# A change to a kernel

A Trainium2 kernel in raw Bass. Each change is traced through the code before it is run; then its result is given, and at the end why.

## The inputs

From the reference program:

~~~python
kernel_name = 'mk_conv_preact_d2_conv_nhwc128_1a0757'
~~~

The reference program's inputs, by name, type and shape:

~~~text
x: float32 [16, 128, 128, 128]
L0_conv_w_qkv: float32 [128, 384]
L0_conv_w_out: float32 [128, 128]
L0_conv_b_out: float32 [128]
L0_conv_g_ln: float32 [1, 1, 1, 128]
L0_conv_b_ln: float32 [1, 1, 1, 128]
L1_conv_A_kernel: float32 [128, 7, 7]
L1_conv_B_kernel: float32 [128, 7, 7]
L1_conv_gate_A_kernel: float32 [128, 7, 7]
L1_conv_gate_B_kernel: float32 [128, 7, 7]
L1_conv_W_out: float32 [128, 128]
L1_conv_b_out: float32 [128]
~~~

## The kernel

This version passes the check below. Parts that the changes do not touch are left out, as marked.

~~~python
from contextlib import ExitStack
import numpy as np
import concourse.bass as bass
from concourse import mybir
F32 = mybir.dt.float32
BF16 = mybir.dt.bfloat16
ALU = mybir.AluOpType
ACT = mybir.ActivationFunctionType
AX = mybir.AxisListType
P = 128
IMGS, HT, WD, C = 16, 128, 128, 128
N = HT * WD
HEADS, DH = 4, 32
GROUP = 4
GN_EPS, LN_EPS, H_EPS = 1e-5, 1e-5, 1e-6
KS = 7
TAPS = KS * KS
STEPS = 8
EXP_MAX = 30.0
A_FREE = 1.0 - 0.5 ** STEPS
TPC = 8
CT = TPC * P
NCH = N // CT
ROWS_CH = CT // WD
STAT_T = 16
STAT_CH = N // (STAT_T * P)
STAT_RING = 4
BR, BC_ = 16, 8
NP_, NQ = HT // BR, WD // BC_
PADL = 3
QUADS = [(0, 0, 0, 0), (0, 1, 0, 2), (1, 0, 10, 0), (1, 1, 10, 2)]
QSIZE = [(BR - r0) * (BC_ - c0) for _, _, r0, c0 in QUADS]
QBASE = [0, 4 * QSIZE[0], 0, 4 * QSIZE[2]]
WIDE = 4 * (QSIZE[0] + QSIZE[1])
NARROW = 4 * (QSIZE[2] + QSIZE[3])
NARROW_K = 6 * BC_
CB = 4
NBLK = C // CB
TC = 2
TRING = 4
GCH = 16
NGRP = C // GCH
BPG = GCH // CB
ZI, ZJ = 2 * BR + 5, 2 * BC_ + 5
# ... lines 45 to 52 left out
def build(nc, x, w_qkv, w_out0, b_out0, g_ln, b_ln, kB, kGB, kA, kGA, w_out1, b_out1,
          ident_d, group_d, head_d, sel_d, out):
    x1_d = nc.dram_tensor("x1_scratch", (IMGS, NQ + 1, HT, BC_, C), F32).ap()
    wide_d = nc.dram_tensor("toeplitz_wide", (C // TC, P, TC * WIDE), BF16).ap()
    narrow_d = nc.dram_tensor("toeplitz_narrow", (C // TC, NARROW_K, TC * NARROW), BF16).ap()
    norm_d = nc.dram_tensor("norm_rows", (IMGS, 2, C), F32).ap()
    with ExitStack() as whole:
        def keep(name, shape, dt=F32):
            return whole.enter_context(nc.sbuf_tensor(name, shape, dt))
# ... lines 62 to 68 left out
        sums2 = keep("sums2", [P, 2, IMGS])
        corner = keep("corner", [P, KS, KS, IMGS])
        setup(nc, x, kB, kGB, ident_d, group_d, sel_d, b_ln, wide_d, narrow_d,
              ident, group, bln_col, scale1, shift1)
        layer0(nc, x, w_qkv, w_out0, b_out0, g_ln, head_d, x1_d, ident, scale1, shift1, sums2)
        corner_block(nc, kA, kGA, x1_d, norm_d, ident, group, bln_col, sums2, scale2, shift2, corner)
        layer1(nc, w_out1, b_out1, b_ln, x1_d, wide_d, narrow_d, norm_d, ident, corner, out)
class Tally:
    def __init__(self, eng, sem):
        self.eng, self.sem, self.n = eng, sem, 0
    def then(self, ins):
        ins.then_inc(self.sem, 1)
        self.n += 1
        self.eng.wait_ge(self.sem, self.n)
def setup(nc, x, kB, kGB, ident_d, group_d, sel_d, b_ln, wide_d, narrow_d,
          ident, group, bln_col, scale1, shift1):
    NB = BR * 2 + 6 * 2
    BANKS = 4
    TPG = GCH // TC
    with ExitStack() as ctx:
        sb = lambda n, s, d=F32: ctx.enter_context(nc.sbuf_tensor(n, s, d))
        ps = lambda n, s, d=F32: ctx.enter_context(nc.psum_tensor(n, s, d))
        sem = lambda n: ctx.enter_context(nc.semaphore(n))
# ... lines 92 to 127 left out
        NCONST = 6
        HALF = STAT_T * C // 2
# ... lines 130 to 142 left out
        def _(sp):
            sp.wait_ge(s_dve, 1)
            for dst, src in ((ident[:], ident_d), (group[:], group_d), (self32[:], sel_d),
                             (taps[0:TAPS, 0, :], kB), (taps[0:TAPS, 1, :], kGB), (bln_col[:], b_ln)):
                sp.dma_start(dst, src).then_inc(s_const, 16)
            with sp.Fori(0, NGRP) as g:
                for k in range(BANKS):
                    sp.wait_ge(s_tfree[k], (g + 1) * (NB // BANKS))
                for b in range(TPG):
                    sp.dma_start(wide_d[g * TPG + b].rearrange("p (c e) -> p c e", c=TC),
                                 table[:, b * TC:(b + 1) * TC, 0:WIDE]).then_inc(s_tstored, 16)
                    sp.dma_start(narrow_d[g * TPG + b].rearrange("p (c e) -> p c e", c=TC),
                                 table[0:NARROW_K, b * TC:(b + 1) * TC, WIDE:WIDE + NARROW]
                                 ).then_inc(s_tstored, 16)
            sp.wait_ge(s_tstored, NGRP * TPG * 32)
            def load(img, n):
                src = x[img].rearrange("(n p t) c -> n p (t c)", p=P, t=STAT_T)[n]
                sp.dma_start(xs[:, n % STAT_RING, :], src).then_inc(s_x[n % STAT_RING], 16)
            def slot_free(img, n):
                for s in (s_sq, s_xdve, s_xpool):
                    sp.wait_ge(s, img * STAT_CH + n + 1)
            for n in range(STAT_RING):
                load(0, n)
            with sp.Fori(0, IMGS - 1) as img:
                for n in range(STAT_CH):
                    slot_free(img, n)
                    load(img + (n + STAT_RING) // STAT_CH, (n + STAT_RING) % STAT_CH)
            for n in range(STAT_CH - STAT_RING):
                slot_free(IMGS - 1, n)
                load(IMGS - 1, n + STAT_RING)
        @block.gpsimd
        def _(pool):
            with pool.Fori(0, IMGS) as img:
                for n in range(STAT_CH):
                    pool.wait_ge(s_x[n % STAT_RING], 16 * (img * (STAT_CH // STAT_RING) + n // STAT_RING + 1))
                    src = xs[:, n % STAT_RING, 0:HALF]
                    if n == 1:
                        pool.wait_ge(s_red, img)
                        nc.gpsimd.tensor_tensor(accx[:, 0:HALF], xs[:, 0, 0:HALF], src, ALU.add).then_inc(s_xpool, 2)
                    elif n > 1:
                        pool.wait_ge(s_xpool, img * STAT_CH + n)
                        nc.gpsimd.tensor_tensor(accx[:, 0:HALF], accx[:, 0:HALF], src, ALU.add).then_inc(s_xpool, 1)
            nc.gpsimd.memset(half[:], -0.5).then_inc(s_pow, 1)
            pool.wait_ge(s_pow, 1)
            pool.wait_ge(s_stat, 2)
            nc.gpsimd.tensor_tensor(scale1[:], var[:], half[:], ALU.pow).then_inc(s_pow, 1)
        @block.tensor
        def _(pe):
            pe.wait_ge(s_ready, 1)
            with pe.Fori(0, NGRP) as g:
                for j, (q, dp, dq, r, c0, off) in enumerate(rows):
                    k = j % BANKS
                    pe.wait_ge(s_tfree[k], g * (NB // BANKS) + j // BANKS)
                    i0 = 21 - (r + 6 - BR * dp)
                    for s in range(c0, BC_):
                        j0 = 13 - (s + 6 - BC_ * dq)
                        mm = nc.tensor.matmul(
                            psT[k][:, (s - c0) * 4 * GCH:(s - c0 + 1) * 4 * GCH],
                            sel[:, j0, i0:i0 + BR, :].rearrange("t i j -> t (i j)"), tap_hl[:, :, bass.ds(g * GCH, GCH)],
                            start=True, stop=True)
                    mm.then_inc(s_trow, 1)
            with pe.Fori(0, IMGS) as img:
                pe.wait_ge(s_red, img + 1)
                pe.wait_ge(s_sums, img)
                for a in range(2):
                    mm = nc.tensor.matmul(psS[a][:, 0:1], red[:, a, :], ones[:], start=True, stop=True)
                mm.then_inc(s_summed, 1)
            pe.wait_ge(s_sums, IMGS)
            nc.tensor.matmul(psG[:, 0:2 * IMGS], group[:], sums[:].rearrange("p a b -> p (a b)"),
                             start=True, stop=True).then_inc(s_group, 1)
        @block.scalar
        def _(act):
            with act.Fori(0, NGRP) as g:
                for j in range(1, NB, 2):
                    act.wait_ge(s_trow, g * NB + j + 1)
                    if j == 1:
                        act.wait_ge(s_tstored, g * (TPG * 32))
                    evac(nc.scalar.copy, j, j % BANKS).then_inc(s_tfree[j % BANKS], 1)
            with act.Fori(0, IMGS) as img:
                for n in range(STAT_CH):
                    k = n % STAT_RING
                    act.wait_ge(s_x[k], 16 * (img * (STAT_CH // STAT_RING) + n // STAT_RING + 1))
                    if n == 0:
                        act.wait_ge(s_red, img)
                        dst = accs[:]
                    else:
                        act.wait_ge(s_accs, img * (STAT_CH - 1) + max(n - 2, 0))
                        dst = sq[:, n % 2, :]
                    nc.scalar.activation(dst, xs[:, k, :], ACT.Square).then_inc(s_sq, 1)
        @block.vector
        def _(dve):
            t = Tally(dve, s_dve)
            t.then(nc.vector.memset(taps[:], 0.0))
            t.then(nc.vector.memset(ones[:], 1.0))
            dve.wait_ge(s_const, 16 * NCONST)
            for j0 in range(14):
                t.then(nc.vector.tensor_copy(sel[:, j0], self32[:].rearrange("t (a b) -> t a b", b=ZJ)[:, :, j0:j0 + BC_]))
            t.then(nc.vector.tensor_scalar(taps[:, 0, :], taps[:, 0, :], 0.5, None, ALU.mult))
            t.then(nc.vector.tensor_copy(tap_hl[:, 0:2, :], taps[:]))
            nc.vector.tensor_tensor(tap_hl[:, 2:4, :], taps[:], tap_hl[:, 0:2, :],
                                    ALU.subtract).then_inc(s_ready, 1)
            with dve.Fori(0, NGRP) as g:
                for j in range(0, NB, 2):
                    dve.wait_ge(s_trow, g * NB + j + 1)
                    if j == 0:
                        dve.wait_ge(s_tstored, g * (TPG * 32))
                    evac(nc.vector.tensor_copy, j, j % BANKS).then_inc(s_tfree[j % BANKS], 1)
            with dve.Fori(0, IMGS) as img:
                for n in range(STAT_CH):
                    dve.wait_ge(s_x[n % STAT_RING], 16 * (img * (STAT_CH // STAT_RING) + n // STAT_RING + 1))
                    src = xs[:, n % STAT_RING, HALF:]
                    if n == 0:
                        ins = nc.vector.tensor_copy(accx[:, HALF:], src)
                    else:
                        dve.wait_ge(s_xdve, img * STAT_CH + n)
                        ins = nc.vector.tensor_tensor(accx[:, HALF:], accx[:, HALF:], src, ALU.add)
                    ins.then_inc(s_xdve, 1)
                    if n:
                        dve.wait_ge(s_sq, img * STAT_CH + n + 1)
                        dve.wait_ge(s_accs, img * (STAT_CH - 1) + n - 1)
                        nc.vector.tensor_tensor(accs[:], accs[:], sq[:, n % 2, :], ALU.add).then_inc(s_accs, 1)
                dve.wait_ge(s_xdve, (img + 1) * STAT_CH)
                dve.wait_ge(s_xpool, (img + 1) * STAT_CH)
                dve.wait_ge(s_accs, (img + 1) * (STAT_CH - 1))
                dve.wait_ge(s_summed, img)
                nc.vector.tensor_reduce(red[:, 0, :], accx[:].rearrange("p (t c) -> p c t", c=C), AX.X, ALU.add)
                nc.vector.tensor_reduce(red[:, 1, :], accs[:].rearrange("p (t c) -> p c t", c=C), AX.X, ALU.add
                                        ).then_inc(s_red, 1)
                dve.wait_ge(s_summed, img + 1)
                nc.vector.tensor_copy(sums[:, 0, bass.ds(img, 1)], psS[0][:, 0:1])
                nc.vector.tensor_copy(sums[:, 1, bass.ds(img, 1)], psS[1][:, 0:1]).then_inc(s_sums, 1)
            dve.wait_ge(s_group, 1)
            norm_scale(nc, dve, t, psG, stat, var, s_stat)
            dve.wait_ge(s_pow, 2)
            t.then(nc.vector.scalar_tensor_tensor(shift1[:], stat[:, 0, :], -1.0, scale1[:],
                                                  ALU.mult, ALU.mult))
def norm_scale(nc, dve, t, psG, stat, var, s_stat):
    t.then(nc.vector.tensor_copy(stat[:].rearrange("p a b -> p (a b)"), psG[:, 0:2 * IMGS]))
    t.then(nc.vector.tensor_tensor(var[:], stat[:, 0, :], stat[:, 0, :], ALU.mult))
    ins = nc.vector.tensor_tensor(var[:], stat[:, 1, :], var[:], ALU.subtract)
    ins.then_inc(s_stat, 1)
# ... lines 284 to 286 left out
def layer0(nc, x, w_qkv, w_out0, b_out0, g_ln, head_d, x1_d, ident, scale1, shift1, sums2):
    with ExitStack() as ctx:
        sb = lambda n, s, d=F32: ctx.enter_context(nc.sbuf_tensor(n, s, d))
        ps = lambda n, s, d=F32: ctx.enter_context(nc.psum_tensor(n, s, d))
        sem = lambda n: ctx.enter_context(nc.semaphore(n))
        X = [sb(f"X{n}", [P, TPC, C]) for n in range(NCH)]
# ... lines 293 to 316 left out
        M = sb("M", [P, 2, C])
# ... lines 318 to 374 left out
        NCONST = 5
        ACUT = TPC * 3 // 4
        B_SLOTS, C_SLOTS = NCH + 2, NCH + 7
# ... lines 378 to 388 left out
        SEQ = seq
        def x_chunk(img, n):
            return x[img].rearrange("(n p t) c -> n p t c", p=P, t=TPC)[n]
        @block.sync
        def _(sp):
            for dst, src in ((wqkv[:], w_qkv), (head[:], head_d), (wo[:, 0, :], w_out0),
                             (brow[:, 0, :], b_out0.partition_broadcast(P)),
                             (grow[:], g_ln.partition_broadcast(P))):
                sp.dma_start(dst, src).then_inc(s_const, 16)
            for n in range(NCH):
                sp.dma_start(X[n][:], x_chunk(0, n)).then_inc(s_x[n], 16)
            def reload(img, n):
                sp.wait_ge(s_store[n], 48 * (img + 1))
                sp.wait_ge(s_sqx, img * NCH + n + 1)
                sp.wait_ge(s_accx, img * NCH + n + 1)
                sp.wait_ge(s_accx_dve, img * NCH + n + 1)
                sp.dma_start(X[n][:], x_chunk(img + 1, n)).then_inc(s_x[n], 16)
            def image(img, last):
                for n in range(NCH):
                    sp.wait_ge(s_x1, img * NCH + n + 1)
                    rows = x1_d[img, :, ROWS_CH * n:ROWS_CH * (n + 1)].rearrange("q h j c -> h q (j c)")
                    flat = X[n][:].rearrange("p t c -> p (t c)")
                    cut = (TPC - PADL) * C
                    sp.dma_start(rows[:, 0:NQ, PADL * C:], flat[:, 0:cut]).then_inc(s_store[n], 16)
                    sp.dma_start(rows[:, 1:NQ + 1, 0:PADL * C], flat[:, cut:]).then_inc(s_store[n], 16)
                    sp.dma_start(rows[:, 0, 0:PADL * C], flat[15:P:16, cut:]).then_inc(s_store[n], 16)
                    if not last and n >= 4:
                        reload(img, n - 4)
                if not last:
                    for n in range(NCH - 4, NCH):
                        reload(img, n)
            with sp.Fori(0, IMGS - 1) as img:
                image(img, False)
            image(IMGS - 1, True)
            for n in range(NCH):
                sp.wait_ge(s_store[n], 48 * IMGS)
# ... lines 425 to 433 left out
            def turn_x(img, n, phase):
                pe.wait_ge(s_x[n], 16 * img + 16)
                fill_psx(img, lambda t: X[n][:, t, :], seqT[(phase, n)])
# ... lines 437 to 471 left out
            def turn_q(img, n):
                pe.wait_ge(s_qn, img * NCH + n + 1)
                fill_psx(img, lambda t: q[n % 3][:, t, :], seqQ[n])
# ... lines 475 to 520 left out
        def _(act):
            def norm_out(img, n, phase, g):
                act.wait_ge(psx_ready, img * SEQ + seqT[(phase, n)] + 1)
                act.wait_ge(psk_ready, img * 2 * NCH + max(g - 1, 0))
                nc.scalar.activation(gT[n % 2][:], psX[:], ACT.Identity, bias=norm[:, 1:2],
                                     scale=norm[:, 0:1]).then_inc(psx_drained, 1)
            def exp_k(img, n):
                act.wait_ge(s_nmax, img * NCH + n + 1)
                act.wait_ge(et_ready, img * NCH + max(n - 1, 0))
                nc.scalar.activation(ekT[n % 2][:], psK[:], ACT.Exp, bias=nmax[:, n + 1:n + 2],
                                     accum_out=ksum_c[:, n:n + 1]).then_inc(k_exped, 1)
                nc.scalar.activation(corr[:, n:n + 1], nmax[:, n:n + 1], ACT.Exp, bias=nmax[:, n + 1:n + 2],
                                     scale=-1.0).then_inc(s_corr, 1)
            with act.Fori(0, IMGS) as img:
                act.wait_ge(s_norm, img + 1)
                for n in range(B_SLOTS):
                    if n < NCH:
                        norm_out(img, n, "k", n)
                    if 0 <= n - 1 < NCH:
                        exp_k(img, n - 1)
                act.wait_ge(s_m, img * 7 + 3)
                nc.scalar.activation(ctxg[:], psW[:, 0:P], ACT.Identity, bias=norm[:, 1:2],
                                     scale=norm[:, 0:1]).then_inc(s_m, 1)
                for n in range(C_SLOTS):
                    if 0 <= n - 4 < NCH:
                        act.wait_ge(o_ready, img * NCH + n - 4 + 1)
                        act.wait_ge(s_vsum, img * NCH + n - 4)
                        nc.scalar.activation(sqo[:], psW[:].rearrange("p (t a c) -> p t a c", t=TPC, a=2)[:, :, 0, :],
                                             ACT.Square).then_inc(s_sqo, 1)
                        act.wait_ge(s_x1, img * NCH + max(n - 4 - 1, 0))
                        nc.scalar.copy(y[(n - 4) % 2][:], psW[:].rearrange("p (t a c) -> p t a c", t=TPC, a=2)[:, :, 1, :]
                                       ).then_inc(s_yraw, 1)
                    if 0 <= n - 3 < NCH:
                        act.wait_ge(psx_ready, img * SEQ + seqQ[n - 3] + 1)
                        act.wait_ge(o_ready, img * NCH + n - 3)
                        nc.scalar.copy(qT[:], psX[:]).then_inc(psx_drained, 1)
                    if n < NCH:
                        norm_out(img, n, "q", NCH + n)
                    if 0 <= n - 1 < NCH:
                        act.wait_ge(q_subbed, img * NCH + n - 1 + 1)
                        nc.scalar.activation(q[(n - 1) % 3][:], q[(n - 1) % 3][:], ACT.Exp).then_inc(s_qexp, 1)
                    if 0 <= n - 5 < NCH:
                        act.wait_ge(s_x1, img * NCH + n - 5 + 1)
                        if n - 5 == 0:
                            act.wait_ge(s_red, img)
                            dst = accs
                        else:
                            act.wait_ge(s_accs, img * (NCH - 1) + max(n - 5 - 2, 0))
                            dst = sqx[(n - 5) % 2]
                        nc.scalar.activation(dst[:], X[n - 5][:], ACT.Square).then_inc(s_sqx, 1)
        @block.vector
        def _(dve):
# ... lines 573 to 579 left out
            t.then(nc.vector.tensor_reduce(mean_w[:, 1:2], brow[:, 0, :], AX.X, ALU.add))
            t.then(nc.vector.tensor_scalar(mean_w[:], mean_w[:], 1.0 / C, None, ALU.mult))
            for src, i, f in ((wo, 0, 1.0), (brow, 1, 1.0 / HEADS)):
                ins = nc.vector.tensor_scalar(src[:, 0, :], src[:, 0, :], mean_w[:, i:i + 1], f,
                                              ALU.subtract, ALU.mult)
                ins.then_inc(s_centred, 1)
            dve.wait_ge(s_centred, 2)
            t.then(nc.vector.tensor_scalar(grow[:], grow[:], float(np.sqrt(C)), None, ALU.mult))
            t.then(nc.vector.tensor_tensor(wo[:, 1, :], wo[:, 0, :], grow[:], ALU.mult))
            t.then(nc.vector.tensor_tensor(brow[:, 1, :], brow[:, 0, :], grow[:], ALU.mult))
            def max_k(img, n):
                dve.wait_ge(psk_ready, img * 2 * NCH + n + 1)
# ... lines 592 to 596 left out
            def copy_ek(img, n):
                dve.wait_ge(et_ready, img * NCH + n + 1)
                dve.wait_ge(ctx_done, img * NCH + max(n - 1, 0))
                nc.vector.tensor_copy(ek[n % 2][:].rearrange("p t c -> p (t c)"), psW[:, 0:CT]).then_inc(ek_ready, 1)
            def add_up(img, n):
# ... lines 602 to 604 left out
                nc.vector.scalar_tensor_tensor(ksum[:, n + 1:n + 2], ksum[:, n:n + 1], corr[:, n:n + 1],
                                               ksum_c[:, n:n + 1], ALU.mult, ALU.add)
                nc.vector.scalar_tensor_tensor(
                    acc[:], acc[:], corr[:, n:n + 1], psW[:, CT + 512 * (n % 2):CT + 512 * (n % 2) + C],
                    ALU.mult, ALU.add).then_inc(acc_done, 1)
            with dve.Fori(0, IMGS) as img:
                nc.vector.tensor_copy(norm[:, 0:1], scale1[:, bass.ds(img, 1)])
                nc.vector.tensor_copy(norm[:, 1:2], shift1[:, bass.ds(img, 1)]).then_inc(s_norm, 1)
                for n in range(B_SLOTS):
                    if 0 <= n - 1 < NCH:
# ... lines 615 to 621 left out
                dve.wait_ge(s_m, img * 7 + 1)
                nc.vector.tensor_scalar(accn[:], acc[:], rk[:], None, ALU.mult).then_inc(s_m, 1)
                dve.wait_ge(s_m, img * 7 + 5)
                nc.vector.tensor_tensor(ctxT[:], psW[:, 512:512 + P], head[:], ALU.mult).then_inc(s_m, 1)
                dve.wait_ge(s_m, img * 7 + 7)
                nc.vector.tensor_tensor(M[:].rearrange("p a c -> p (a c)"), psW[:, 1024:1024 + 2 * C],
                                        brow[:].rearrange("p a c -> p (a c)"), ALU.add).then_inc(s_mready, 1)
                for n in range(C_SLOTS):
# ... lines 630 to 643 left out
                    if 0 <= n - 4 < NCH:
# ... lines 645 to 647 left out
                        rs = rstd[:, m % 2, :].unsqueeze(2).to_broadcast([P, TPC, C])
                        nc.vector.tensor_tensor(y[m % 2][:], y[m % 2][:], rs, ALU.mult).then_inc(s_y, 1)
                    if 1 <= n - 6 < NCH:
                        m = n - 6
# ... lines 652 to 678 left out
                dve.wait_ge(st_ready, img + 1)
                nc.vector.tensor_copy(sums2[:, :, bass.ds(img, 1)].squeeze(2), psX[:, 0:CT:512]).then_inc(st_taken, 1)
        @block.gpsimd
        def _(pool):
            nc.gpsimd.memset(half[:], -0.5).then_inc(s_half, 1)
            nc.gpsimd.memset(ceps[:], C * LN_EPS).then_inc(s_half, 1)
            pool.wait_ge(s_half, 2)
            with pool.Fori(0, IMGS) as img:
                for n in range(C_SLOTS):
                    if 0 <= n - 4 < NCH:
                        m = n - 4
                        pool.wait_ge(s_vsum, img * NCH + m + 1)
                        nc.gpsimd.tensor_tensor(rstd[:, m % 2, :], vsum[:, m % 2, :], ceps[:],
                                                ALU.add).then_inc(s_rstd1, 1)
                        pool.wait_ge(s_rstd1, img * NCH + m + 1)
                        nc.gpsimd.tensor_tensor(rstd[:, m % 2, :], rstd[:, m % 2, :], half[:],
                                                ALU.pow).then_inc(s_rstd, 1)
                    if 0 <= n - 2 < NCH:
                        m = n - 2
                        pool.wait_ge(s_qinv, img * NCH + m + 1)
                        qv = q[m % 3][:].rearrange("p t (h d) -> p (t h) d", d=DH)
                        iv = qinv[:, m % 3, :].unsqueeze(2).to_broadcast([P, TPC * HEADS, DH])
                        nc.gpsimd.tensor_tensor(qv, qv, iv, ALU.mult).then_inc(s_qn, 1)
                    if 0 <= n - 4 < NCH:
                        m = n - 4
                        pool.wait_ge(s_y, img * NCH + m + 1)
                        nc.gpsimd.tensor_tensor(X[m][:], X[m][:], y[m % 2][:], ALU.add).then_inc(s_x1, 1)
                        pool.wait_ge(s_x1, img * NCH + m + 1)
                        if m == 1:
                            pool.wait_ge(s_red, img)
                            nc.gpsimd.tensor_tensor(accx[:, 0:ACUT], X[0][:, 0:ACUT], X[1][:, 0:ACUT], ALU.add
                                                    ).then_inc(s_accx, 2)
                        elif m > 1:
                            pool.wait_ge(s_accx, img * NCH + m)
                            nc.gpsimd.tensor_tensor(accx[:, 0:ACUT], accx[:, 0:ACUT], X[m][:, 0:ACUT], ALU.add
                                                    ).then_inc(s_accx, 1)
def corner_block(nc, kA, kGA, x1_d, norm_d, ident, group, bln_col, sums2, scale2, shift2, corner):
    HW_ = KS - 1
    WIN = 2 * HW_ + 1
    LO, HI = HW_ * WIN, (HW_ + 1) * WIN
    PIECES = [(0, 15, 5, 3), (3, 16, 0, 3), (6, 0, 3, 5), (11, 1, 0, 2)]
    with ExitStack() as ctx:
        sb = lambda n, s, d=F32: ctx.enter_context(nc.sbuf_tensor(n, s, d))
        ps = lambda n, s, d=F32: ctx.enter_context(nc.psum_tensor(n, s, d))
        sem = lambda n: ctx.enter_context(nc.semaphore(n))
# ... lines 724 to 755 left out
        def _(sp):
            sp.dma_start(ka[:], kA).then_inc(s_const, 16)
            sp.dma_start(kga[:], kGA).then_inc(s_const, 16)
            for pair in range(IMGS // 2):
                for k in range(2):
                    sp.wait_ge(s_win[k], pair * 8)
                    im = x1_d[pair * 2 + k]
                    for a, r, nr in ((0, HT - HW_, HW_), (1, 0, KS)):
                        at = 0
                        for _, q, j, nj in PIECES:
                            sp.dma_start(tok[at:at + nr * nj, k, a, :], im[q, r:r + nr, j:j + nj, :]
                                         ).then_inc(s_tok[k], 16)
                            at += nr * nj
            sp.wait_ge(s_rows, 2)
            sp.dma_start(norm_d, rows[:]).then_inc(s_rout, 16)
            sp.wait_ge(s_rout, 16)
        @block.gpsimd
        def _(pool):
            nc.gpsimd.memset(half[:], -0.5).then_inc(s_pow, 1)
            pool.wait_ge(s_pow, 1)
            pool.wait_ge(s_stat, 2)
            nc.gpsimd.tensor_tensor(scale2[:], var[:], half[:], ALU.pow).then_inc(s_pow, 1)
        @block.tensor
        def _(pe):
            pe.wait_ge(s_sums, 1)
            nc.tensor.matmul(psG[:, 0:2 * IMGS], group[:], stat[:].rearrange("p a b -> p (a b)"),
                             start=True, stop=True).then_inc(s_sums, 1)
            pe.wait_ge(s_norm, 1)
            nc.tensor.transpose(psR[0:IMGS, 0, :], scale2[:], ident[:])
            nc.tensor.transpose(psR[0:IMGS, 1, :], shift2[:], ident[:]).then_inc(s_rows, 1)
            for pair in range(IMGS // 2):
                for k in range(2):
                    pe.wait_ge(s_tok[k], pair * 128 + 128)
                    pe.wait_ge(s_win[k], pair * 8)
                    nc.tensor.transpose(psT[k][:, 0, 0:LO], tok[0:LO, k, 0, :], ident[0:LO, 0:LO])
                    nc.tensor.transpose(psT[k][:, 1, 0:HI], tok[0:HI, k, 1, :], ident[0:HI, 0:HI]
                                        ).then_inc(s_turned, 1)
        @block.scalar
        def _(act):
            act.wait_ge(s_norm, 1)
            for pair in range(IMGS // 2):
                for k in range(2):
                    img = pair * 2 + k
                    act.wait_ge(s_turned, pair * 2 + k + 1)
                    for half_, rows_, nr in ((0, slice(0, HW_), HW_), (1, slice(HW_, WIN), KS)):
                        at = 0
                        for col, _, _, ncol in PIECES:
                            cols = slice(col, col + ncol)
                            src = psT[k][:, half_, at:at + nr * ncol].rearrange("p (r c) -> p r c", c=ncol)
                            nc.scalar.activation(win[:, rows_, cols, img], src, ACT.Identity,
                                                 bias=shift2[:, img:img + 1], scale=scale2[:, img:img + 1]
                                                 ).then_inc(s_win[k], 1)
                            at += nr * ncol
            flat = lambda z: z[:].rearrange("p a b i -> p (a b i)")
            act.wait_ge(s_gate, TAPS)
            nc.scalar.activation(flat(gate), flat(gate), ACT.Sigmoid).then_inc(s_sig, 1)
            act.wait_ge(s_gate, TAPS + 1)
            nc.scalar.activation(flat(cpow), flat(a), ACT.Sigmoid, scale=-1.0).then_inc(s_sig, 1)
            nc.scalar.activation(flat(corner), flat(a), ACT.Sigmoid).then_inc(s_sig, 1)
        @block.vector
        def _(dve):
            t = Tally(dve, s_chain)
            bln = lambda: bln_col[:]
            t.then(nc.vector.tensor_scalar(cross[:], sums2[:, 0, :], bln(), 2.0, ALU.mult, ALU.mult))
            t.then(nc.vector.tensor_tensor(cross[:], sums2[:, 1, :], cross[:], ALU.add))
            t.then(nc.vector.tensor_scalar(bb[:, 0:1], bln(), float(N), None, ALU.mult))
            t.then(nc.vector.tensor_tensor(bb[:, 1:2], bb[:, 0:1], bln(), ALU.mult))
            t.then(nc.vector.tensor_scalar(stat[:, 0, :], sums2[:, 0, :], bb[:, 0:1], None, ALU.add))
            nc.vector.tensor_scalar(stat[:, 1, :], cross[:], bb[:, 1:2], None, ALU.add).then_inc(s_sums, 1)
            dve.wait_ge(s_sums, 2)
            norm_scale(nc, dve, t, psG, stat, var, s_stat)
            dve.wait_ge(s_pow, 2)
            t.then(nc.vector.tensor_scalar(stat[:, 0, :], stat[:, 0, :], bln(), -1.0, ALU.subtract, ALU.mult))
            nc.vector.tensor_tensor(shift2[:], stat[:, 0, :], scale2[:], ALU.mult).then_inc(s_norm, 1)
            dve.wait_ge(s_rows, 1)
            nc.vector.tensor_copy(rows[:], psR[0:IMGS, :, :]).then_inc(s_rows, 1)
            dve.wait_ge(s_const, 32)
            for k in range(2):
                dve.wait_ge(s_win[k], 8 * (IMGS // 2))
            for u in range(KS):
                for v in range(KS):
                    i = u * KS + v
                    src = win[:, HW_ - u:HW_ - u + KS, HW_ - v:HW_ - v + KS, :].rearrange("p a b i -> p a (b i)")
                    dst = gate[:].rearrange("p a b i -> p a (b i)")
                    if i == 0:
                        ins = nc.vector.tensor_scalar(dst, src, kga[:, 0:1], None, ALU.mult)
                    else:
                        dve.wait_ge(s_gate, i)
                        ins = nc.vector.scalar_tensor_tensor(dst, src, kga[:, i:i + 1], dst, ALU.mult, ALU.add)
                    ins.then_inc(s_gate, 1)
            f3 = lambda z: z[:].rearrange("p a b i -> p (a b) i")
            dve.wait_ge(s_sig, 1)
            nc.vector.tensor_tensor(f3(a), f3(gate), ka[:].unsqueeze(2).to_broadcast([C, TAPS, IMGS]),
                                    ALU.mult).then_inc(s_gate, 1)
            dve.wait_ge(s_sig, 3)
            flat = lambda z: z[:].rearrange("p a b i -> p (a b i)")
            for i in range(3):
                t.then(nc.vector.tensor_scalar(flat(cp1), flat(cpow), 1.0, 1.0 if i else 1.0 / A_FREE,
                                               ALU.add, ALU.mult))
                t.then(nc.vector.tensor_tensor(flat(corner), flat(corner), flat(cp1), ALU.mult))
                t.then(nc.vector.tensor_tensor(flat(cpow), flat(cpow), flat(cpow), ALU.mult))
def layer1(nc, w_out1, b_out1, b_ln, x1_d, wide_d, narrow_d, norm_d, ident, corner, out):
    HQ = [(0, 8), (8, 8)]
    NST = 2 * NP_
    MB = (NQ + 1) * NP_
    RES = 4
    RING = 4
    STG = 4
    LEAD = 2
    with ExitStack() as ctx:
        sb = lambda n, s, d=F32: ctx.enter_context(nc.sbuf_tensor(n, s, d))
        ps = lambda n, s, d=F32: ctx.enter_context(nc.psum_tensor(n, s, d))
        sem = lambda n: ctx.enter_context(nc.semaphore(n))
# ... lines 869 to 909 left out
        ht_ready = sem("d_ht_ready")
        ht_evac = sem("d_ht_evac")
        s_fixed = sem("d_fixed")
        o_ready = sem("d_o_ready")
        s_added = sem("d_added")
        block = ctx.enter_context(nc.Block())
        bias, bl = h[0:1, 0, :], h[0:1, 1, :]
        res = tbuf[:].rearrange("p a g c -> p (a g c)").rearrange("p (k e) -> p k e", k=RES)
        hT = ubuf[:].rearrange("p g c -> p (g c)").rearrange("p (k e) -> p k e", k=2)
        FIX = {HT - 3 + y - (NP_ - 1) * BR if y < 3 else y - 3: (NP_ - 1 if y < 3 else 0, y) for y in range(KS)}
        def stage_parts(img, pr, q0, nq):
            def rows(h0, n):
                return x1_d[img, q0:q0 + nq, h0:h0 + n].rearrange("q h j c -> (h j) q c")
            if pr == 0:
                return [(slice(0, PADL * BC_), rows(HT - PADL, PADL)),
                        (slice(PADL * BC_, P), rows(0, BR - PADL))]
            return [(slice(0, P), rows(pr * BR - PADL, BR))]
        NPART = [len(stage_parts(0, pr, 0, 8)) for pr in range(NP_)]
        LANDED = [16 * sum(NPART[z // 2] for z in range(st % STG, st + 1, STG)) for st in range(NST)]
        CW = CB // 2
        words = xhl[:].rearrange("p a k m e -> p (a k m e)").bitcast(F32).rearrange(
            "p (a k q b w) -> p a k q b w", a=2, k=NBLK, q=NQ + 1, w=CW)
        downs = down[:].rearrange("p k a m e -> p (k a m e)").bitcast(F32).rearrange(
            "p (k a q b w) -> p k a q b w", k=RING, a=2, q=NQ + 1, w=CW)
        def half_of(a, st):
            pr, hf = st // 2, st % 2
            q0, nq = HQ[hf]
            v = xhl[:, a].rearrange("p k (q b) e -> p q b k e", b=NP_)
            return v[:, q0:q0 + nq, pr]
        def rows_of(st):
            return stage[st % STG][:].rearrange("p q (k e) -> p q k e", e=CB)
        @block.sync
        def _(sp):
# ... lines 943 to 947 left out
                sp.dma_start(narrow[0:NARROW_K, k], narrow_d[part].rearrange("p (c e) -> p c e", c=TC)
                             ).then_inc(s_t[k], 16)
            def load_rows(nth, img):
                sp.wait_ge(xl_done, nth * NST)
                sp.dma_start(nrow[:], norm_d[img].partition_broadcast(P)).then_inc(s_nrow, 16)
            def load_stage(nth, img, st):
                pr, hf = st // 2, st % 2
                sp.wait_ge(xl_done, nth * NST + max(st - STG + 1, 0))
                for part, src in stage_parts(img, pr, *HQ[hf]):
                    sp.dma_start(stage[st % STG][part], src).then_inc(s_st[st % STG], 16)
            sp.wait_ge(s_chain, 7)
            for i in range(3):
                sp.dma_start(bias_k[i:i + 1, 0, :], bias3[:, i, :]).then_inc(s_bias_k, 16)
            for k in range(TRING):
                load_table(k, k)
            load_rows(0, 0)
            for st in range(NST):
                load_stage(0, 0, st)
            with sp.Fori(0, IMGS) as img:
                nxt = (img + 1) % IMGS
                with sp.Fori(0, NBLK // 2 - 1) as it:
                    for k in range(TRING):
                        sp.wait_ge((conv_half, conv_ready)[k % 2], img * NBLK + it * 2 + k // 2 + 1)
                        load_table(it * TRING + TRING + k, k)
                load_rows(img + 1, nxt)
                for st in range(STG):
                    load_stage(img + 1, nxt, st)
                def load_res(r):
                    k = r % RES
                    if r >= RES:
                        sp.wait_ge(s_out[k], 16 * (img * (BR // RES) + r // RES))
                    src = x1_d[img, :, r:HT:BR].rearrange("q p j c -> q p (j c)")
                    cut = (BC_ - PADL) * C
                    sp.dma_start(res[:, k, 0:cut], src[0:NQ, :, PADL * C:]).then_inc(s_res[k], 16)
                    sp.dma_start(res[:, k, cut:], src[1:NQ + 1, :, 0:PADL * C]).then_inc(s_res[k], 16)
                sp.wait_ge(h_done, img * NGRP + NGRP - 1)
                load_res(0)
                load_res(1)
                sp.wait_ge(h_done, img * NGRP + NGRP)
                for r in range(BR + 1):
                    if r >= 1:
                        m = r - 1
                        sp.wait_ge(s_added, img * BR + m + 1)
                        dst = out[img, m:HT:BR].rearrange("p (q s) c -> q p (s c)", s=BC_)
                        sp.dma_start(dst, res[:, m % RES, :]).then_inc(s_out[m % RES], 16)
                    if r + 2 < BR:
                        load_res(r + 2)
                    if r + STG < NST:
                        load_stage(img + 1, nxt, r + STG)
                    if r == BR - 4:
                        sp.wait_ge(conv_ready, img * NBLK + NBLK)
                        for k in range(TRING):
                            load_table(k, k)
            for k in range(RES):
                sp.wait_ge(s_out[k], 16 * IMGS * BR // RES)
            for k in range(TRING):
                sp.wait_ge(s_t[k], 32 * (IMGS * (NBLK // 2) + 1))
        def scale_stage(pool, nth, st):
            pr, hf = st // 2, st % 2
            if st == 0:
                pool.wait_ge(s_nrow, 16 * nth + 16)
            k = st % STG
            pool.wait_ge(s_st[k], nth * LANDED[NST - STG + k] + LANDED[st])
            v = stage[k][:]
            nc.gpsimd.tensor_tensor(v, v, nrow[:, 0:1, :].to_broadcast([P, HQ[hf][1], C]),
                                    ALU.mult).then_inc(s_scaled, 1)
        def shift_stage(dve, nth, st):
            hf = st % 2
            dve.wait_ge(s_scaled, nth * NST + st + 1)
            v = stage[st % STG][:]
            nc.vector.tensor_tensor(v, v, nrow[:, 1:2, :].to_broadcast([P, HQ[hf][1], C]),
                                    ALU.add).then_inc(s_normed, 1)
        def high_stage(act, nth, st):
            act.wait_ge(s_normed, nth * NST + st + 1)
            nc.scalar.copy(half_of(0, st), rows_of(st)).then_inc(xh_done, 1)
        def low_stage(dve, nth, st):
            dve.wait_ge(xh_done, nth * NST + st + 1)
            nc.vector.tensor_tensor(half_of(1, st), rows_of(st), half_of(0, st), ALU.subtract
                                    ).then_inc(xl_done, 1)
        def wrap_stage(dve, nth, st):
            dve.wait_ge(xl_done, nth * NST + st + 1)
            nc.vector.tensor_copy(words[:, :, :, NQ, st // 2], words[:, :, :, 0, st // 2]).then_inc(s_wrap, 1)
        @block.gpsimd
        def _(pool):
            def stages(nth):
                for st in range(NST):
                    scale_stage(pool, nth, st)
            def move_down(k, blk):
                src = words[0:NARROW_K, :, blk].squeeze(2).rearrange("p a q b w -> p a q (b w)")
                dst = downs[0:NARROW_K, k].squeeze(1).rearrange("p a q b w -> p a q (b w)")
                nc.gpsimd.tensor_copy(dst[:, :, :, 0:(NP_ - 1) * CW], src[:, :, :, CW:])
                nc.gpsimd.tensor_copy(dst[:, :, :, (NP_ - 1) * CW:], src[:, :, :, 0:CW]).then_inc(s_down, 1)
            stages(0)
            pool.wait_ge(s_chain, 2)
            with pool.Fori(0, IMGS) as img:
                with pool.Fori(0, RING) as k:
                    pool.wait_ge(s_wrap, img * NP_ + NP_)
                    pool.wait_ge(xl_done, img * NST + NST)
                    move_down(bass.ds(k, 1), bass.ds(k, 1))
                with pool.Fori(0, NBLK // RING - 1) as it:
                    for k in range(RING):
                        pool.wait_ge(conv_ready, img * NBLK + it * RING + k + 1)
                        move_down(slice(k, k + 1), bass.ds(it * RING + (RING + k), 1))
                stages(img + 1)
        @block.tensor
        def _(pe):
            pe.wait_ge(s_const, 48)
            pe.wait_ge(s_chain, 7)
            pe.wait_ge(s_bias_k, 48)
            def conv_channel(k, ci, tk, blk):
                dst = psC[k][:, ci]
                n = 0
                for q, (dp, dq, r0, c0) in enumerate(QUADS):
                    tab = wide[:, tk, ci % TC] if q < 2 else narrow[:, tk, ci % TC]
                    tab = tab[:, QBASE[q]:QBASE[q] + 4 * QSIZE[q]]
                    tab = tab.rearrange("p (a e) -> p a e", a=2)
                    if c0 == 0:
                        o = dst[:, :, r0 * BC_:]
                    elif r0 == 0:
                        o = dst.rearrange("p v (r s) -> p (v r) s", s=BC_)[:, :, c0:]
                    else:
                        o = dst.rearrange("p v (r s) -> p v r s", s=BC_)[:, :, r0:, c0:]
                    for hl, part in ((0, 0), (0, 1), (1, 0)):
                        cols = slice(dq * NP_, dq * NP_ + P)
                        if dp:
                            lhs = down[:, k, hl, cols, ci]
                        else:
                            lhs = xhl[:, hl, bass.ds(blk, 1), cols, ci].squeeze(1)
                        mm = nc.tensor.matmul(o, lhs, tab[:, part, :], start=(n == 0), stop=(n == 11))
                        n += 1
                return mm
            with pe.Fori(0, IMGS) as img:
                with pe.Fori(0, NBLK // RING) as it:
                    pe.wait_ge(xh_done, img * NST + NST)
                    pe.wait_ge(xl_done, img * NST + NST)
                    pe.wait_ge(s_wrap, img * NP_ + NP_)
                    pe.wait_ge(ht_evac, img * BR)
                    pe.wait_ge(s_added, img * BR)
                    for k in range(RING):
                        pe.wait_ge(s_down, img * NBLK + it * RING + k + 1)
                        pe.wait_ge(s_prod[k], img * (NBLK // RING) + it)
                        for ci in range(CB):
                            tk = (k * CB + ci) // TC % TRING
                            use = RING * CB // (TC * TRING)
                            if ci % TC == 0:
                                pe.wait_ge(s_t[tk], img * (NBLK // 2 * 32) + it * (use * 32)
                                           + 32 * (k * CB // (TC * TRING) + 1))
                            mm = conv_channel(k, ci, tk, it * RING + k)
                            if ci == TC - 1:
                                mm.then_inc(conv_half, 1)
                        mm.then_inc(conv_ready, 1)
                pe.wait_ge(h_done, img * NGRP + NGRP)
                for r in range(BR + 1):
                    if r < BR:
                        pe.wait_ge(ht_evac, img * BR + r)
                        for s in range(BC_):
                            mm = nc.tensor.transpose(psH[:, s, :], h[:, r * BC_ + s, :], ident[:])
                        mm.then_inc(ht_ready, 1)
                    if r >= 1:
                        m = r - 1
                        pe.wait_ge(ht_evac, img * BR + m + 1)
                        if m in FIX:
                            nfix = sum(1 for z in FIX if z <= m)
                            pe.wait_ge(s_fixed, img * KS + nfix)
                        pe.wait_ge(s_added, img * BR + m)
                        for b in range(2):
                            nc.tensor.matmul(psO[:, b * 512:(b + 1) * 512].rearrange("p (s c) -> p s c", c=C),
                                             ones3[:], bias_k[:].to_broadcast([3, 4, C]), start=True, stop=False)
                            for s in range(4 * b, 4 * b + 4):
                                mm = nc.tensor.matmul(psO[:, s * C:(s + 1) * C], hT[:, m % 2, s * P:(s + 1) * P],
                                                      w[:], start=False, stop=(s % 4 == 3))
                        mm.then_inc(o_ready, 1)
        @block.scalar
        def _(act):
            for st in range(NST):
                if st == 0:
                    act.wait_ge(s_chain, 2)
                high_stage(act, 0, st)
            with act.Fori(0, IMGS) as img:
                u = ubuf[:].rearrange("p g c -> p (g c)")
                def exp_ln(g):
                    act.wait_ge(s_expo, img * NGRP + g + 1)
                    nc.scalar.activation(u, u, ACT.Exp).then_inc(s_exp, 1)
                    act.wait_ge(s_exp, img * NGRP + g + 1)
                    nc.scalar.activation(u, u, ACT.Ln, bias=1.0).then_inc(s_ln, 1)
                for g in range(NGRP):
                    for b in range(BPG):
                        if b == 2 and g >= 1:
                            exp_ln(g - 1)
                        blk = g * BPG + b
                        act.wait_ge(conv_ready, img * NBLK + blk + 1)
                        if blk == 0:
                            for k in range(RES):
                                act.wait_ge(s_out[k], 16 * (img * (BR // RES)))
                        if b == 0 and g >= 2:
                            act.wait_ge(h_done, img * NGRP + g - 1)
                        nc.scalar.activation(tbuf[:, g % 2, b * CB:(b + 1) * CB, :], psC[blk % RING][:, :, 1, :],
                                             ACT.Tanh, scale=0.5).then_inc(th_done, 1)
                exp_ln(NGRP - 1)
                act.wait_ge(conv_ready, img * NBLK + NBLK)
                for st in range(LEAD):
                    high_stage(act, img + 1, st)
                for r in range(NST):
                    if r < BR:
                        act.wait_ge(ht_ready, img * BR + r + 1)
                        act.wait_ge(o_ready, img * BR + max(r - 1, 0))
                        nc.scalar.activation(hT[:, r % 2, :], psH[:].rearrange("p s c -> p (s c)"), ACT.Copy,
                                             bias=A_FREE * H_EPS, scale=A_FREE).then_inc(ht_evac, 1)
                    if r + LEAD < NST:
                        high_stage(act, img + 1, r + LEAD)
        @block.vector
        def _(dve):
            t = Tally(dve, s_chain)
            t.then(nc.vector.memset(narrow[:].rearrange("p a c e -> p (a c e)"), 0.0))
            t.then(nc.vector.memset(down[:].rearrange("p k a m e -> p (k a m e)"), 0.0))
            t.then(nc.vector.memset(ones3[:], 1.0))
            dve.wait_ge(s_const, 48)
            t.then(nc.vector.tensor_tensor(bias, bias, bl, ALU.add))
            for i in range(3):
                ins = nc.vector.tensor_copy(bias3[:, i, :], bias)
                if i == 2:
                    t.then(ins)
                else:
                    ins.then_inc(s_bias, 1)
                    dve.wait_ge(s_bias, i + 1)
                    t.then(nc.vector.tensor_tensor(bias, bias, bias3[:, i, :], ALU.subtract))
            for st in range(NST):
                shift_stage(dve, 0, st)
                low_stage(dve, 0, st)
                if st % 2:
                    wrap_stage(dve, 0, st - 1)
            def product(img, g, b):
                blk = g * BPG + b
                dve.wait_ge(th_done, img * NBLK + blk + 1)
                tb = tbuf[:, g % 2, b * CB:(b + 1) * CB, :]
                nc.vector.scalar_tensor_tensor(tb, tb, 1.0, psC[blk % RING][:, :, 0, :], ALU.add, ALU.mult
                                               ).then_inc(s_prod[blk % RING], 1)
            def exponent(img, g):
                for k in range(RING):
                    dve.wait_ge(s_prod[k], img * (NBLK // RING) + (g + 1) * (BPG // RING))
                tb = tbuf[:, g % 2].rearrange("p g c -> p (g c)")
                nc.vector.tensor_scalar(ubuf[:].rearrange("p g c -> p (g c)"), tb, EXP_MAX, None,
                                        ALU.min).then_inc(s_expo, 1)
            def softplus(img, g):
                dve.wait_ge(s_ln, img * NGRP + g + 1)
                hv = h[:, :, g * GCH:(g + 1) * GCH].rearrange("p o c -> p c o")
                nc.vector.tensor_tensor(hv, tbuf[:, g % 2], ubuf[:], ALU.max).then_inc(h_done, 1)
            with dve.Fori(0, IMGS) as img:
                for g in range(NGRP):
                    product(img, g, 0)
                    product(img, g, 1)
                    if g >= 1:
                        softplus(img, g - 1)
                    product(img, g, 2)
                    product(img, g, 3)
                    exponent(img, g)
                for st in range(LEAD):
                    shift_stage(dve, img + 1, st)
                softplus(img, NGRP - 1)
                for r in range(NST):
                    low_stage(dve, img + 1, r)
                    if r % 2:
                        wrap_stage(dve, img + 1, r - 1)
                    if r in FIX:
                        pr, yy = FIX[r]
                        dve.wait_ge(ht_evac, img * BR + r + 1)
                        cor = corner[:, yy, :, bass.ds(img, 1)].squeeze(2)
                        last = hT[:, r % 2, 5 * P + (NQ - 1) * NP_ + pr:8 * P:P]
                        first = hT[:, r % 2, pr:4 * P:P]
                        nc.vector.tensor_tensor(last, last, cor[:, 0:3], ALU.mult)
                        nc.vector.tensor_tensor(first, first, cor[:, 3:7], ALU.mult).then_inc(s_fixed, 1)
                    if r < BR:
                        k = r % RES
                        dve.wait_ge(o_ready, img * BR + r + 1)
                        dve.wait_ge(s_res[k], 32 * (img * (BR // RES) + r // RES + 1))
                        nc.vector.tensor_tensor(res[:, k, :], psO[:], res[:, k, :], ALU.add).then_inc(s_added, 1)
                    if r + LEAD < NST:
                        shift_stage(dve, img + 1, r + LEAD)
def kernel(x, L0_conv_w_qkv, L0_conv_w_out, L0_conv_b_out, L0_conv_g_ln, L0_conv_b_ln, L1_conv_A_kernel,
           L1_conv_B_kernel, L1_conv_gate_A_kernel, L1_conv_gate_B_kernel, L1_conv_W_out, L1_conv_b_out):
    import concourse.bacc as bacc
    from concourse.bass_utils import run_bass_kernel_spmd
    f = lambda a: np.ascontiguousarray(np.asarray(a))
    taps_first = lambda k: np.ascontiguousarray(np.asarray(k).reshape(C, TAPS).T)
    arrays = {
        "x": f(x).reshape(IMGS, N, C),
        "w_qkv": f(L0_conv_w_qkv), "w_out0": f(L0_conv_w_out), "b_out0": f(L0_conv_b_out),
        "g_ln": f(L0_conv_g_ln).reshape(C), "b_ln": f(L0_conv_b_ln).reshape(C, 1),
        "kB": taps_first(L1_conv_B_kernel), "kGB": taps_first(L1_conv_gate_B_kernel),
        "kA": f(L1_conv_A_kernel).reshape(C, TAPS), "kGA": f(L1_conv_gate_A_kernel).reshape(C, TAPS),
        "w_out1": f(L1_conv_W_out), "b_out1": f(L1_conv_b_out),
        "ident": np.eye(P, dtype=np.float32),
        "group": np.kron(np.eye(C // GROUP), np.full((GROUP, GROUP), 1.0 / (GROUP * N))).astype(np.float32),
        "head": np.kron(np.eye(HEADS), np.full((DH, DH), DH ** -0.5)).astype(np.float32),
        "sel": selection_table(),
    }
    nc = bacc.Bacc("TRN2", target_bir_lowering=False, num_devices=1)
    args = [nc.dram_tensor("in_" + k, a.shape, mybir.dt.from_np(a.dtype), kind="ExternalInput").ap()
            for k, a in arrays.items()]
    out = nc.dram_tensor("out", (IMGS, HT, WD, C), F32, kind="ExternalOutput").ap()
    build(nc, *args, out)
    r = run_bass_kernel_spmd(nc, [{"in_" + k: a for k, a in arrays.items()}], core_ids=[0])
    return r.results[0]["out"]
~~~

## The check

Each version is built for the chip and then run in the instruction-level simulator with its race detector on. The run must end, and the outputs must be finite and agree with the reference within bounds. A version can fail by a data race, a semaphore race, a deadlock, NaN or inf, wrong values, a read of memory that it has not written, or a refusal by the build. The simulator fills memory that was never written with NaN and refuses most reads of bytes that still belong to an earlier tile.

## Change 1, to the kernel above

~~~diff
--- before.py
+++ after.py
@@ -1145,7 +1145,7 @@
                                              ACT.Tanh, scale=0.5).then_inc(th_done, 1)
                 exp_ln(NGRP - 1)
                 act.wait_ge(conv_ready, img * NBLK + NBLK)
-                for st in range(LEAD):
+                for st in range(LEAD - 1):
                     high_stage(act, img + 1, st)
                 for r in range(NST):
                     if r < BR:
@@ -1153,8 +1153,8 @@
                         act.wait_ge(o_ready, img * BR + max(r - 1, 0))
                         nc.scalar.activation(hT[:, r % 2, :], psH[:].rearrange("p s c -> p (s c)"), ACT.Copy,
                                              bias=A_FREE * H_EPS, scale=A_FREE).then_inc(ht_evac, 1)
-                    if r + LEAD < NST:
-                        high_stage(act, img + 1, r + LEAD)
+                    if r + LEAD - 1 < NST:
+                        high_stage(act, img + 1, r + LEAD - 1)
         @block.vector
         def _(dve):
             t = Tally(dve, s_chain)
@@ -1192,6 +1192,14 @@
                 dve.wait_ge(s_ln, img * NGRP + g + 1)
                 hv = h[:, :, g * GCH:(g + 1) * GCH].rearrange("p o c -> p c o")
                 nc.vector.tensor_tensor(hv, tbuf[:, g % 2], ubuf[:], ALU.max).then_inc(h_done, 1)
+            def fix_row(img, r):
+                pr, yy = FIX[r]
+                dve.wait_ge(ht_evac, img * BR + r + 1)
+                cor = corner[:, yy, :, bass.ds(img, 1)].squeeze(2)
+                last = hT[:, r % 2, 5 * P + (NQ - 1) * NP_ + pr:8 * P:P]
+                first = hT[:, r % 2, pr:4 * P:P]
+                nc.vector.tensor_tensor(last, last, cor[:, 0:3], ALU.mult)
+                nc.vector.tensor_tensor(first, first, cor[:, 3:7], ALU.mult).then_inc(s_fixed, 1)
             with dve.Fori(0, IMGS) as img:
                 for g in range(NGRP):
                     product(img, g, 0)
@@ -1204,18 +1212,13 @@
                 for st in range(LEAD):
                     shift_stage(dve, img + 1, st)
                 softplus(img, NGRP - 1)
+                fix_row(img, 0)
                 for r in range(NST):
                     low_stage(dve, img + 1, r)
                     if r % 2:
                         wrap_stage(dve, img + 1, r - 1)
-                    if r in FIX:
-                        pr, yy = FIX[r]
-                        dve.wait_ge(ht_evac, img * BR + r + 1)
-                        cor = corner[:, yy, :, bass.ds(img, 1)].squeeze(2)
-                        last = hT[:, r % 2, 5 * P + (NQ - 1) * NP_ + pr:8 * P:P]
-                        first = hT[:, r % 2, pr:4 * P:P]
-                        nc.vector.tensor_tensor(last, last, cor[:, 0:3], ALU.mult)
-                        nc.vector.tensor_tensor(first, first, cor[:, 3:7], ALU.mult).then_inc(s_fixed, 1)
+                    if r + 1 in FIX:
+                        fix_row(img, r + 1)
                     if r < BR:
                         k = r % RES
                         dve.wait_ge(o_ready, img * BR + r + 1)
~~~

### Trace

1. The diff, hunk by hunk.
   - Scalar, before its row loop: `range(LEAD)` becomes `range(LEAD - 1)`, so one `high_stage` instead of two. Touches `xhl`, `stage`, `s_normed`, `xh_done`.
   - Scalar, in the row loop: `high_stage(r + LEAD)` becomes `r + LEAD - 1`, still after the evacuation into `hT`.
   - Vector: new helper `fix_row(img, r)` with the old inline body. Touches `hT`, `corner`, `ht_evac`, `s_fixed`.
   - Vector: `fix_row(img, 0)` is called after `softplus(img, NGRP - 1)`; in trip r the correction is now for row r+1.

2. Constants. `NP_` = 8, `NQ` = 16, `BR` = 16, `NST` = 16, `LEAD` = 2. `FIX` has keys 13, 14, 15 from y = 0..2 (128-3+y-112) and 0..3 from y = 3..6. That is seven rows, matching `KS`.

3. Is every row still corrected exactly once, in the same order? Row 0 comes before the loop. Trips 0, 1, 2 give rows 1, 2, 3; trips 12, 13, 14 give rows 13, 14, 15; trip 15 asks for 16, not a key. The order 0,1,2,3,13,14,15 makes seven increments per image. PE waits for `img * KS + nfix`: 1..4 for rows 0..3, 5..7 for 13..15, each total being reached only after that row's correction.

4. Are the high stages complete? Scalar issues st = 0 before the loop, then trip r issues r+1 while r+1 < 16, so trips 0..14 give 1..15. That is 16 in ascending order, so `xh_done` reaches `nth * NST + NST` as before, and `low_stage`'s `xh_done, nth * NST + st + 1` still names the right stage.

5. Does the start of an image deadlock? Vector issues shift 0 and 1, then `softplus(img, 7)`, which raises `h_done` to 8, then waits in `fix_row(0)` for `ht_evac` 1. Scalar passes `high_stage(0)` on `s_normed` 1, which shift 0 gives. PE passes `h_done, img * NGRP + NGRP`, transposes row 0 with `ht_evac` 0 needed, and raises `ht_ready`. Scalar evacuates row 0 with `o_ready` at `img * BR`, raising `ht_evac` to 1. The wait is met without anything later on the Vector queue.

6. Trip 0 on Vector: `low_stage(0)` needs `xh_done` 1, done. `fix_row(1)` needs `ht_evac` 2. Scalar trip 0 first does `high_stage(1)`, needing `s_normed` 2, already given. Scalar trip 1 needs `ht_ready` 2, from the PE transposes of row 1, which need only `ht_evac` 1 and precede PE's wait for m = 0. It also needs `o_ready` 0. So `ht_evac` 2 arrives. Then Vector waits for `o_ready` 1: PE m = 0 needs `s_fixed` 1 and `s_added` 0, both met.

7. A general trip r, with a correction: `fix_row(r+1)` waits for `ht_evac` r+2. Before evacuation r+1, Scalar must finish `high_stage(r+1)`, which needs shift r+1; Vector issued that at the end of trip r-1 through `r + LEAD`. Stage r+2, whose shift follows at the end of trip r, is only requested by Scalar after evacuation r+1. Could the old order have mattered here? With the former lead, Scalar would demand shift r+2 before evacuation r+1 while Vector withheld it behind the correction; the two Scalar edits remove exactly that cycle.

8. The PE side of evacuation r+1: its transposes sit in PE trip r+1, after m = r-1 of trip r. That product needs `s_added` r-1 and, where applicable, the correction of row r-1; both precede Vector trip r. Scalar also needs `o_ready` r, product r-1 again. No edge returns to Vector trip r's later instructions.

9. Middle and last trips. In trip 12, row 13 needs `ht_evac` 14 and product 11, both behind `s_added` 11 only. In trip 14, row 15 needs `ht_evac` 16: Scalar's `high_stage(15)` in trip 14 uses shift 15 from Vector trip 13; product 13 needs `s_fixed` 5 and `s_added` 13, from trip 12. Trip 15's `low_stage(15)` finds `xh_done` 16. It ends cleanly.

10. Do SP and GpSimd close a cycle? Shift r+2 needs stage r+2 loaded; SP loads it in its trip r-2, on `xl_done` r-1 (stage r-2 finished) and `s_added` up to row r-3. All precede Vector trip r. `load_res(r)` is in that same SP trip, earlier. GpSimd's `scale_stage` needs only landed data, after `move_down`. The chain always points backwards in Vector order.

11. Is `hT` raced now that a correction runs one row ahead? `fix_row(r+1)` touches slot (r+1)%2 while PE reads row r from the other slot. Its own slot was filled by evacuation r+1, on which it waits, and the prior readers, product r-1, finished before that through `o_ready` r. The next overwrite, row r+3, waits for `o_ready` r+2, hence for product r+1, which waited for `s_fixed`. The two slots are disjoint 1024-element halves.

12. `hT` aliases `ubuf`: could `fix_row(0)` or evacuation 0 overtake `softplus(7)` reading `ubuf`? `ht_evac` 1 follows `ht_ready`, which follows PE's full `h_done` wait. The next image's `exponent` writes `ubuf` after Vector has seen `o_ready` 16, so the last product has read it.

13. Within `fix_row`, `last` covers column blocks 5..7 and `first` blocks 0..3, disjoint. Only the second increments `s_fixed`; does it cover the first? The Trainium skill describes the VectorE queue as strict FIFO, and the pipe drains between operations, so the increment on the second stands after the first. Neither reads what the other writes. All operands start at partition 0, so the skill's warning about inputs in different quadrants does not arise. Same tensors and shapes keep the operands legal, and `corner` is written in an earlier block.

14. `xhl` and `stage`. Conv reading is fenced by Scalar's `conv_ready, img * NBLK + NBLK`, still before the first high stage. A `stage` slot reloads on `xl_done`, which each `low_stage` raises only after its `xh_done` wait. Delaying high stages moves nothing past those fences. `wrap_stage` reads stage r-1 on its own `xl_done`.

15. Can `s_fixed` or `xh_done` be met by different increments? Each has one incrementing engine in fixed order; an early correction only exceeds a threshold already passed.

16. Weighing: no fault was met. The riskiest new access is `fix_row(r+1)` writing `hT` while Vector still owes add r; `dve.wait_ge(ht_evac, img * BR + r + 1)` in the helper, with r as the advanced row, and Scalar's `o_ready` wait close it, and the reduced Scalar lead keeps that wait reachable. The forecast is a clean run with correct values.

Verdict before the run: it passes the check (chance of passing: 95 in 100).

### Result

The version passed the check. It also gave the right result on a Trainium2 chip.

## Why change 1 passed

A near version deadlocked:

~~~text
DeadlockException: Deadlock detected!
simulate(): machine quiescent with 23 timeline(s) still parked — deadlock:
  core 0 I-6056: parked on SemWait { wait: SyncWait { sync_type: semaphore, id: 218, ant_name: Some("d_stage1"), wait_mode: sem_ge_reg, wait_value: None, wait_reg: Some("Pool_tmp_6051") }, receive_overhead_ns: 35 }
  core 0 I-6790: parked on SemWait { wait: SyncWait { sync_type: semaphore, id: 248, ant_name: Some("d_ht_evac"), wait_mode: sem_ge_reg, wait_value: None, wait_reg: Some("PE_tmp_6787") }, receive_overhead_ns: 29 }
[cut]
~~~

From that version to this one:

~~~diff
--- before.py
+++ after.py
@@ -1146,5 +1146,5 @@
                 exp_ln(NGRP - 1)
                 act.wait_ge(conv_ready, img * NBLK + NBLK)
-                for st in range(LEAD):
+                for st in range(LEAD - 1):
                     high_stage(act, img + 1, st)
                 for r in range(NST):
@@ -1154,6 +1154,6 @@
                         nc.scalar.activation(hT[:, r % 2, :], psH[:].rearrange("p s c -> p (s c)"), ACT.Copy,
                                              bias=A_FREE * H_EPS, scale=A_FREE).then_inc(ht_evac, 1)
-                    if r + LEAD < NST:
-                        high_stage(act, img + 1, r + LEAD)
+                    if r + LEAD - 1 < NST:
+                        high_stage(act, img + 1, r + LEAD - 1)
         @block.vector
         def _(dve):
~~~

The place that could break is Vector's first trip. `fix_row(img, r + 1)` now waits for row r+1's evacuation before the add of row r, and so before `shift_stage(dve, img + 1, r + LEAD)`, the trip's last instruction.

In the near version Scalar trip 0 evacuates row 0 and then runs `high_stage` for stage 2. That needs `s_normed` for shift 2, which Vector issues only after `fix_row` for row 1; that wait needs evacuation 1, queued behind `high_stage` 2. The cycle closes.

The message fits. PE on `d_ht_evac` is likely at row 2's transposes, needing a count of 2. Pool on `d_stage1` is likely at `scale_stage` 5: SP loads stage 5 only after `s_added` 1, and add 0 was never reached.

With `high_stage(act, img + 1, r + LEAD - 1)`, Scalar demands only shift r+1 before evacuation r+1. Vector issued that one trip earlier, or before the loop for stage 1. The starting `range(LEAD - 1)` keeps stages 0 to 15 each done once. Deciding rule, from the code: each engine queue runs in order, so a wait must not need something queued behind it.

The trace in hindsight. The forecast was right. Step 7 decided it: it named the cycle that a Scalar lead of two would form, and the near version's run confirms that cycle. Steps 5, 6 and 10 recount correctly. Step 9 is wrong in "only": `ht_evac` 14 also stands behind Scalar's `high_stage(13)`, whose shift Vector issues at the end of trip 11; that still precedes trip 12, so its conclusion holds.

Step 13 is false in "the pipe drains between operations" as an order for this pair: the Trainium skill says that a next operation that is not held starts earlier, and that the drain is not a data-visibility fence. The pair of multiplies with one increment stood in the earlier kernel too, and the race detector reported nothing.

The result settles the doubt about a wait cycle and about the `hT` slots in the simulator. No step rested on left-out lines.

To carry over. When a wait moves one row earlier on one engine, list what the awaited engine has queued ahead of the awaited instruction, and check that none of it needs something the waiting engine issues after the wait; here the first trip shows it.
